# A change to a kernel

A Trainium2 kernel in raw Bass. Each change is traced through the code before it is run; then its result is given, and at the end why.

## The kernel

This version passes the check below. Parts that the changes do not touch are left out, as marked.

~~~python
from contextlib import ExitStack
import concourse.bass as bass
from concourse import mybir
from concourse.alu_op_type import AluOpType as ALU
F32 = mybir.dt.float32
BF16 = mybir.dt.bfloat16
F16 = mybir.dt.float16
I32 = mybir.dt.int32
U32 = mybir.dt.uint32
ACT = mybir.ActivationFunctionType
AX = mybir.AxisListType
P = 128
EPS_LN = 1e-5
class MambaSemaphores:
# ... lines 15 to 20 stand in the diff
        self.att_in = new("att_in")
        self.l0_in = new("l0_in")
        self.l1_in = new("l1_in")
        self.w1_in = new("w1_in")
        self.w2_in = new("w2_in")
# ... lines 26 to 29 left out
        self.wcv_made = new("wcv_made")
        self.dg_made = new("dg_made")
        self.var_made = new("var_made")
        self.rstd_made = new("rstd_made")
        self.dve_step = new("dve_step")
        self.ctxT_psum = new("ctxT_psum")
        self.ctxT_made = new("ctxT_made")
        self.wcT_psum = new("wcT_psum")
        self.wcT_made = new("wcT_made")
        self.xw_psum = new("xw_psum")
        self.xw_made = new("xw_made")
        self.a_made = new("a_made")
        self.conv_psum = new("conv_psum")
        self.th_made = new("th_made")
        self.u_made = new("u_made")
        self.xp_psum = new("xp_psum")
        self.hi_made = new("hi_made")
        self.dtl_made = new("dtl_made")
# ... lines 48 to 53 stand in the diff
        self.low_made = new("low_made")
        self.low_added = new("low_added")
        self.delta_made = new("delta_made")
        self.du_made = new("du_made")
        self.du2_made = new("du2_made")
        self.z_normed = new("z_normed")
        self.z_th = new("z_th")
        self.z_made = new("z_made")
        self.region_free = new("region_free")
# ... lines 63 to 128 left out
        self.qk_psum = new("qk_psum")
        self.qk_made = new("qk_made")
        self.e_psum = new("e_psum")
        self.e_copied = new("e_copied")
# ... lines 133 to 170 left out
        self.tiles = tiles
# ... lines 172 to 184 left out
def flamingo_two_layer_kernel(nc, io, out):
    B, L, DM = io["x"].shape
    DC = io["ctx_1024"].shape[2]
    DI = io["L0_xattn_in_proj_w"].shape[0]
    TAPS = io["L0_xattn_conv_w"].shape[1]
    DR = io["L0_xattn_dt_proj_w"].shape[1]
    DS = io["L0_xattn_A_log"].shape[1]
    E0, _, H0 = io["L0_ffn_rw1"].shape
# ... lines 193 to 195 left out
    T = B * L
    NT = T // P
    HH = H0 // 2
    TILES0 = (T * K0 + E0 * (P - 1)) // P
    TILES1 = (T * K1 + E1 * (P - 1)) // P
    CH = 2 * L
    NB = DS * 2
# ... lines 203 to 205 left out
    MAIN, MID, LATE = 18, 5, 7
# ... lines 207 to 211 left out
    with ExitStack() as stack:
        def sb(name, shape, dt=F32, on=stack):
            return on.enter_context(nc.sbuf_tensor(name, shape, dt))
        def semaphore(name):
            return stack.enter_context(nc.semaphore(name))
        bank = stack.enter_context(nc.psum_tensor("bank", [P, 8, 512], F32))
# ... lines 218 to 223 left out
        before = sb("before", [P, P], BF16)
# ... lines 225 to 231 left out
        minus_half = sb("minus_half", [P, NT])
# ... lines 233 to 236 left out
        xs = sb("xs", [P, NT, DM])
        ctxT = sb("ctxT", [P, B, TAPS - 1 + L])
        hg_moe = sb("hg_moe", [P, 2])
        stats = sb("stats", [P, NT, 6])
        meanvar = sb("meanvar", [P, NT, 2])
        vareps = sb("vareps", [P, NT])
        rstd = sb("rstd", [P, NT])
        std = sb("std", [P, NT])
# ... lines 245 to 248 left out
        wqkT = sb("wqkT", [P, 2, P])
        bqk = sb("bqk", [P, 2])
# ... lines 251 to 269 left out
        ln_v = sb("ln_v", [P, 4, CH], on=r1a)
        r1a.close()
        r1a = ExitStack()
        qT = sb("qT", [P, T], on=r1a)
        kT = sb("kT", [P, T], on=r1a)
# ... lines 275 to 286 left out
        r1.close()
        hold1 = sb("hold1", [P, E0 * 2 * H0])
        r2 = ExitStack()
# ... lines 290 to 295 stand in the diff
        hold2 = sb("hold2", [P, E0 * 2 * DM])
        r3 = ExitStack()
        cu = sb("cu", [P, 2, T], on=r3)
        delta = sb("delta", [P, 2, T], on=r3)
        du = sb("du", [P, 2, T], on=r3)
        sz = sb("sz", [P, NT, DM], on=r3)
        bcp = sb("bcp", [P, T], BF16, on=r3)
# ... lines 303 to 305 left out
        dtb = sb("dtb", [P, 2], on=r3)
        dsk = sb("dsk", [P, 2], on=r3)
        a_log = sb("a_log", [P, 2, DS], on=r3)
        a_exp = sb("a_exp", [P, 2, DS], on=r3)
        a_neg = sb("a_neg", [P, 2, DS], on=r3)
# ... lines 311 to 331 stand in the diff
        inflow = sb("inflow", [P, 2, 2, CH], on=r3b)
# ... lines 333 to 338 stand in the diff
        r3g = ExitStack()
        xn = sb("xn", [P, NT, DM], on=r3g)
# ... lines 341 to 395 left out
        att = sb("att", [P, 2 * B, L], on=r3)
        xg_extra = sb("xg_extra", [P, 2, DM], on=r3)
        r3.close()
        def flat(t, n, start=0):
            ap = t[:]
            if len(ap.shape) > 2:
                names = " ".join("abcde"[:len(ap.shape) - 1])
                ap = ap.rearrange(f"p {names} -> p ({names})")
            return ap[:, start:start + n]
        def cols(p):
            return slice(p * CH, (p + 1) * CH)
# ... lines 407 to 411 left out
        for i, (E, K, tiles, H) in enumerate(((E0, K0, TILES0, H0), (E1, K1, TILES1, H1))):
# ... lines 413 to 447 left out
        def slots_freed(ly, k):
            size = RINGS[ly.i]
            last = {n: max(t for t in range(ly.tiles) if t % size == n) for n in range(min(size, ly.tiles))}
            middle, late = range(MAIN, MAIN + MID), range(MAIN + MID, MAIN + MID + LATE)
# ... lines 452 to 488 left out
        def moe_norm(ly, j):
            return ly.i * NT + j + 1
# ... lines 491 to 496 stand in the diff
        COUNT_AT = ((7, NT * E0), (7, 0))
        BASE_BANK = ((5, 6, 3, 2), (5, 6, 3, 4))
# ... lines 499 to 502 left out
        MARK = 3.0e38
# ... lines 504 to 506 left out
        N_CONSTS = 20
        FILLS = 2 + -(-TILES0 // B) - (-TILES1 // B)
# ... lines 509 to 518 stand in the diff
                (dtb[:], io["L0_xattn_dt_proj_b"].rearrange("(h p) -> p h", p=P)),
                (dsk[:], io["L0_xattn_D"].rearrange("(h p) -> p h", p=P)),
                (a_log[:], io["L0_xattn_A_log"].rearrange("(h p) n -> p h n", p=P)),
            ):
                sp.dma_start(dst, src, allow_slow_non_contiguous=True).then_inc(s.mamba_in, 16)
            sp.dma_start(xs[:], io["x"].rearrange("b (s p) d -> p (b s) d", p=P)).then_inc(s.x_in, 16)
            for i, name in enumerate(("g_xattn", "g_ffn")):
                sp.dma_start(gates_raw[:, 2 * i:2 * i + 2], io[name].partition_broadcast(P)).then_inc(s.gates_in, 16)
            sp.dma_start(b1_rows[:], io["L0_ffn_rb1"]).then_inc(s.l0_in, 16)
# ... lines 528 to 530 left out
            ):
                sp.dma_start(dst, src, allow_slow_non_contiguous=True).then_inc(s.att_in, 16)
            quarter = E0 // 4
            def load_w1(q):
# ... lines 535 to 547 stand in the diff
                (sw1[:], io["L0_ffn_sw1"].rearrange("e (k p) h -> p (e k) h", p=P)),
                (sb1[:], io["L0_ffn_sb1"].rearrange("e (m p) -> p e m", p=HH)),
                (sw2[0:HH].rearrange("p e k d -> p (e k) d"), io["L0_ffn_sw2"].rearrange("e (k p) d -> p (e k) d", p=HH)),
                (sw2[HH:HH + 1, :, 1, :], io["L0_ffn_sb2"].unsqueeze(0)),
            ):
                sp.dma_start(dst, src, allow_slow_non_contiguous=True).then_inc(s.l0_in, 16)
# ... lines 554 to 557 left out
            ):
                sp.dma_start(dst, src).then_inc(s.l1_in, 16)
            sp.wait_ge(s.ctxT_made, 2)
            for rows in (xn_rows0, xn_rows1):
                sp.dma_start(rows[0:P, :], flat(ctxT, rows.shape[1])).then_inc(lp.filled, 16)
            fills = 2
            for rows in (y_rows0, y_rows1):
                for t in range(0, rows.shape[0] // P, B):
                    n = min(B, rows.shape[0] // P - t)
                    sp.dma_start(rows[t * P:(t + n) * P, :].rearrange("(t p) d -> p t d", p=P),
# ... lines 568 to 573 stand in the diff
            def store_weights(ly):
                sp.wait_ge(route.weights_made, ly.i + 1)
                sp.dma_start(ly.rows.rearrange("(j p) d -> p j d", p=P)[:, 1:, DM:], ly.above).then_inc(ly.s.xn_out, 16)
            for ly in layers:
                if ly.i == 0:
# ... lines 579 to 583 left out
                    sp.wait_ge(norm.early_xn_out, 16 * NT // 2)
                    sp.wait_ge(ly.s.sh_psum, NSH * 2)
                    load_w1(2)
                    sp.wait_ge(ly.s.base_psum, NT // 2)
# ... lines 588 to 592 left out
                if ly.i == 0:
                    sp.wait_ge(lp.filled, 16 * fills)
# ... lines 595 to 617 left out
        def _(pool):
# ... lines 619 to 643 left out
            const(pool.tensor_scalar(minus_tok[:], tokid[:, 1:], -1.0, None, ALU.mult))
            const(pool.memset(shTA[64:HH + 1], 1.0))
# ... lines 646 to 675 stand in the diff
                            pool.wait_ge(norm.early_var, 1)
                            pool.tensor_tensor(rstd[:, 0:NT // 2], vareps[:, 0:NT // 2], minus_half[:, 0:NT // 2],
# ... lines 678 to 680 left out
            pool.memset(shT_late[64:HH + 1], 1.0).then_inc(a.shT_ones, 1)
            for ly in layers:
# ... lines 683 to 711 left out
                for k in range(ly.K):
                    for j in range(NT):
# ... lines 714 to 716 left out
                        if k < ly.direct:
# ... lines 718 to 722 left out
                            pool.indirect_dma_start(xs[:, j, :], None, ly.y_rows, rows,
                                                    compute_op=ALU.add).then_inc(lp.acc_in[j], 16)
                        else:
# ... lines 726 to 729 left out
                            pool.wait_ge(lp.stored, last)
                            pool.indirect_dma_start(choice_slots(ly, k)[j], None, ly.y_rows, rows
# ... lines 732 to 789 stand in the diff
                if not (isinstance(t, int) and t < 2):
# ... lines 791 to 797 stand in the diff
                                   ACT.Exp, scale=a_of[:, h, bass.ds(m, 1), slot]).then_inc(s.decay_made, 1)
            act.wait_ge(s.region_free, 1)
            act.wait_ge(s.a_made, 2)
            def shared_hidden(n):
                em, c = n % 4, n // 4
                act.wait_ge(layers[0].s.sh_psum, n + 1)
                if c:
# ... lines 805 to 827 stand in the diff
                    act.wait_ge(norm.early_var, 2)
                    for j in (2 * (i - 7), 2 * (i - 7) + 1):
                        act.activation(xnA[:, j, :], xs[:, j, :], ACT.Identity, bias=shift0[:, j:j + 1],
                                       scale=rstd[:, j:j + 1]).then_inc(norm.normed, 1)
# ... lines 832 to 842 left out
            def deviation(n):
                j = norm_order[n - 1][1]
                act.wait_ge(norm.var_found, n)
                act.activation(std[:, j:j + 1], meanvar[:, j, 1:2], ACT.Sqrt, bias=eps[:]).then_inc(norm.std_found, 1)
# ... lines 847 to 855 left out
            def act_choice(ly, n):
# ... lines 857 to 860 left out
                act.activation(slot_hot[:, slot, :], iota_f[:], ACT.Abs, bias=ly.slot_f[:, j, k:k + 1],
                               scale=-1.0).then_inc(a.act_hot_made, 1)
                act.wait_ge(a.act_hot_made, 2 * n + 1)
                act.activation(slot_hot[:, slot, :], slot_hot[:, slot, :], ACT.Relu, bias=tokid[:, j + 1:j + 2],
                               scale=minus_tok[:, j:j + 1]).then_inc(a.act_hot_made, 1)
            for ly in layers:
# ... lines 867 to 940 left out
                for t in range(ly.tiles):
# ... lines 942 to 945 left out
                    if ly.i == 1:
# ... lines 947 to 949 left out
                        act.activation(gate_th[:, t % 2], bank[:, 2 + t % 2, 0:H1], ACT.Tanh,
                                       scale=0.5).then_inc(lp.gate_made, 1)
# ... lines 952 to 957 left out
        def _(pe):
            pe.wait_ge(s.consts, 2)
            pe.wait_ge(s.ctx_in, 16)
            for j in range(NT):
# ... lines 962 to 998 stand in the diff
                    pe.wait_ge(s.b_copied, t)
                pe.matmul(bank[:, 1], pick[:, bass.ds(m, 1), slot].to_broadcast([P, P]), bcp[:, cols(p)],
# ... lines 1001 to 1006 left out
            def ysum(p, t, slot, stop=False):
                for h in range(2):
# ... lines 1009 to 1018 stand in the diff
            def gated_back(p):
                pe.wait_ge(s.gated, 2 * p + 2)
                for b in range(2):
                    for lt in range(2):
                        for h in range(2):
# ... lines 1024 to 1035 stand in the diff
                    for k in range(2):
# ... lines 1037 to 1059 stand in the diff
                for k in range(2):
                    mm = pe.transpose(bank[:, 5 + j // 2, (j % 2 * 2 + k) * P:(j % 2 * 2 + k + 1) * P],
                                      xnA[:, j, k * P:(k + 1) * P], ident[:])
# ... lines 1063 to 1070 left out
            def hidden_half(n, k):
# ... lines 1072 to 1077 left out
                mm = pe.matmul(bank[0:HH, HIDDEN_BANK[n]], sw1[:, em // 2 * 2 + k, em % 2 * HH:(em % 2 + 1) * HH],
                               xnTA[:, k, :] if c == 0 else xnT[:, k, cols(1)], start=k == 0, stop=k == 1)
                if k == 1:
# ... lines 1081 to 1086 stand in the diff
            broadcast_c(0, DS - 1, DS // 2 - 1, 1)
            broadcast_b(1, DS, 0, 0)
            ysum(0, DS - 2, 0)
# ... lines 1090 to 1092 left out
            pe.wait_ge(a.e_copied, B)
# ... lines 1094 to 1165 left out
            for ly in layers:
# ... lines 1167 to 1296 left out
                def down(t, e):
# ... lines 1298 to 1300 left out
                    dst = bank[:, 6 + t % 2, 0:DM]
# ... lines 1302 to 1311 left out
                if ly.i == 0:
                    pe.wait_ge(s.w1_in, 64)
                    pe.wait_ge(s.w2_in, 80)
# ... lines 1315 to 1332 left out
        def _(dve):
            def link(ins):
                ins.then_inc(s.dve_step, 1)
# ... lines 1336 to 1356 stand in the diff
            link(ins)
            for j in range(NT):
# ... lines 1359 to 1364 stand in the diff
            dve.wait_ge(s.hcb_made, 1)
            def silu_u(q):
                p, h = q // 2, q % 2
                dve.wait_ge(s.th_made, q + 1)
                link(dve.tensor_scalar(cu[:, h, cols(p)], bank[:, CONV_BANK[q]], 0.5, hcb[:, h:h + 1],
# ... lines 1370 to 1394 stand in the diff
                dve.wait_ge(s.parts_made, 4 * p + 2)
# ... lines 1396 to 1428 stand in the diff
                    dve.wait_ge(s.inflow_made, 2 * t + h + 1)
                    if not (isinstance(t, int) and t < 1):
                        dve.wait_ge(s.prod_made, 2 * (t - 1) + h + 1)
                    dve.tensor_tensor_scan(state[:, h], bank[:, DECAY_BANK[h]],
                                           inflow[:, slot, h], 0.0, ALU.mult, ALU.add).then_inc(s.scanned, 1)
                for h in range(2):
                    if h == 0:
                        dve.wait_ge(s.c_bcast, t + 1)
                    dve.wait_ge(s.scanned, 2 * t + h + 1)
                    if not (isinstance(t, int) and t < 2):
                        dve.wait_ge(s.y_summed, 2 * (t - 2) + h + 1)
                    dve.tensor_tensor(prod[:, slot, h], state[:, h], bank[:, 3],
                                      ALU.mult).then_inc(s.prod_made, 1)
            dve.wait_ge(s.region_free, 1)
# ... lines 1443 to 1445 left out
            def mark(ins):
                ins.then_inc(s.dve_step, 1)
# ... lines 1448 to 1477 left out
            def take_logits(ly, j0, n, b):
                dve.tensor_tensor(ly.logits[:, j0:j0 + n, 0:ly.E],
                                  bank[:, b, 0:n * ly.E].rearrange("p (j e) -> p j e", e=ly.E),
                                  (rbias0, rbias1)[ly.i][:].unsqueeze(1).to_broadcast([P, n, ly.E]),
                                  ALU.add).then_inc(norm.taken, 1)
# ... lines 1483 to 1485 left out
            def find_top(ly, j0, n):
                for j in range(j0, j0 + n):
                    ins = dve.max(top[:, j, :], ly.logits[:, j, 0:ly.E])
                link(ins)
                link(dve.memset(top[:, j0:j0 + n, ly.K:], LOWEST))
            def choose(ly, j0, n):
                for j in range(j0, j0 + n):
                    ins = dve.match_replace(ly.cut[:, j, :], top[:, j, :], ly.logits[:, j, :], MARK)
# ... lines 1494 to 1497 left out
            def add_base(ly, j):
                dve.wait_ge(ly.s.base_psum, j // 2 * 2 + 2)
                dve.scalar_tensor_tensor(xs[:, j, :], bank[:, BASE_BANK[ly.i][j // 2], j % 2 * DM:(j % 2 + 1) * DM],
                                         hg_moe[:, ly.i:ly.i + 1], xs[:, j, :], ALU.mult, ALU.add
# ... lines 1502 to 1512 stand in the diff
                if i == 1:
                    gate(0)
# ... lines 1515 to 1520 left out
                if i == 4:
# ... lines 1522 to 1524 left out
                    dve.tensor_scalar(vareps[:, 0:NT // 2], meanvar[:, 0:NT // 2, 1], EPS_LN, None,
                                      ALU.add).then_inc(norm.early_var, 1)
                if i == 5:
                    early_shift()
            ly0, late = layers[0], NT // 2
# ... lines 1530 to 1614 left out
            for ly in layers:
# ... lines 1616 to 1625 left out
                E, K = ly.E, ly.K
# ... lines 1627 to 1739 left out
def kernel(**inputs):
# ... lines 1741 to 1744 left out
    arrays, io = {}, {}
    for name, value in inputs.items():
        value = _np.ascontiguousarray(value)
        arrays[f"in_{name}"] = value
        io[name] = nc.dram_tensor(f"in_{name}", value.shape, mybir.dt.from_np(value.dtype), kind="ExternalInput").ap()
# ... lines 1750 to 1753 left out
~~~

## The check

Each version is built for the chip and then run in the instruction-level simulator with its race detector on. The run must end, and the outputs must be finite and agree with the reference within bounds. A version can fail by a data race, a semaphore race, a deadlock, NaN or inf, wrong values, a read of memory that it has not written, or a refusal by the build. The simulator fills memory that was never written with NaN and refuses most reads of bytes that still belong to an earlier tile.

## Change 1, to the kernel above

~~~diff
--- before.py
+++ after.py
@@ -15,6 +15,7 @@
     def __init__(self, new):
         self.consts = new("consts")
         self.ctx_in = new("ctx_in")
+        self.w_in = new("w_in")
         self.mamba_in = new("mamba_in")
         self.gates_in = new("gates_in")
         self.x_in = new("x_in")
@@ -48,6 +49,7 @@
         self.parts_made = new("parts_made")
         self.dpre_psum = new("dpre_psum")
         self.abs_made = new("abs_made")
+        self.relu_made = new("relu_made")
         self.exp_made = new("exp_made")
         self.ln_made = new("ln_made")
         self.w_made_1 = new("w_made_1")
@@ -290,6 +292,12 @@
         w2 = sb("w2", [HH + 1, E0, 2, DM], on=r2)
         r2.close()
         r2 = ExitStack()
+        sb("w2_early", [P, E0 * 3 // 4, 2, DM], on=r2)
+        exp_v = sb("exp_v", [P, 4, CH], on=r2)
+        th = sb("th", [P, 2, CH], on=r2)
+        ln_late = sb("ln_late", [P, 2, CH], on=r2)
+        r2.close()
+        r2 = ExitStack()
         wgu = sb("wgu", [P, E1 * 2, 2, H1], on=r2)
         wd = sb("wd", [P, E1, DM], on=r2)
         r2.close()
@@ -311,21 +319,12 @@
         dg = sb("dg", [P, 2, P], on=r3)
         hg = sb("hg", [P, 1], on=r3)
         r3a = ExitStack()
-        r3f = ExitStack()
-        ctx_nat = sb("ctx_nat", [P, NT, DC], on=r3f)
-        wcv = sb("wcv", [P, 2, TAPS, DC], on=r3f)
-        r3f.close()
-        exp_v = sb("exp_v", [P, 4, CH], on=r3a)
+        ctx_nat = sb("ctx_nat", [P, NT, DC], on=r3a)
+        wcv = sb("wcv", [P, 2, TAPS, DC], on=r3a)
         wip = sb("wip", [P, 2, DC], on=r3a)
         wcT = sb("wcT", [P, TAPS, 2, P], on=r3a)
         xpw = sb("xpw", [DR + NB, DI], on=r3a)
         dtw = sb("dtw", [P, 2, DR], on=r3a)
-        wxT = sb("wxT", [P, 2, P], on=r3a)
-        dtpT = sb("dtpT", [DR, 2, P], on=r3a)
-        dtl = sb("dtl", [DR, T], on=r3a)
-        th = sb("th", [P, 2, CH], on=r3a)
-        part = sb("part", [P, CH], on=r3a)
-        part16 = sb("part16", [P, CH], BF16, on=r3a)
         r3a.close()
         r3b = ExitStack()
         b_sb = sb("b_sb", [P, 2, CH], on=r3b)
@@ -333,6 +332,12 @@
         state = sb("state", [P, 2, CH], on=r3b)
         prod = sb("prod", [P, 2, 2, CH], on=r3b)
         r3b.close()
+        sb("scan_hold", [P, 12, CH], on=r3)
+        part = sb("part", [P, CH], on=r3)
+        part16 = sb("part16", [P, CH], BF16, on=r3)
+        dtl = sb("dtl", [DR, CH], on=r3)
+        wxT = sb("wxT", [P, 2, P], on=r3)
+        dtpT = sb("dtpT", [DR, 2, P], on=r3)
         r3.close()
         r3 = ExitStack()
         attT = sb("attT", [P, B, 2, L], on=r3)
@@ -491,6 +496,8 @@
         def decay_of(h):
             return bank[:, DECAY_BANK[h]].rearrange("p (b l) -> p b l", b=2)
         CONV_BANK = (5, 6, 7, 0)
+        XP_BANK = (1, 7)
+        DT_BANK = (5, 6, 0, 7)
         Y_BANK = ((5, 6), (7, 0))
         LOGIT_BANKS = ((5, 3), (0, 0))
         RANK_AT = ((7, 0), (6, 0))
@@ -509,10 +516,13 @@
         block = stack.enter_context(nc.Block())
         @block.sync
         def _(sp):
-            sp.dma_start(ctx_nat[:], io["ctx_1024"].rearrange("b (s p) d -> p (b s) d", p=P)).then_inc(s.ctx_in, 16)
             for dst, src in (
                 (wip[:], io["L0_xattn_in_proj_w"].rearrange("(h p) d -> p h d", p=P)),
                 (cw[:], io["L0_xattn_conv_w"].rearrange("(h p) k -> p h k", p=P)),
+            ):
+                sp.dma_start(dst, src, allow_slow_non_contiguous=True).then_inc(s.w_in, 16)
+            sp.dma_start(ctx_nat[:], io["ctx_1024"].rearrange("b (s p) d -> p (b s) d", p=P)).then_inc(s.ctx_in, 16)
+            for dst, src in (
                 (cb[:], io["L0_xattn_conv_b"].rearrange("(h p) -> p h", p=P)),
                 (xpw[:], io["L0_xattn_x_proj_w"]),
                 (dtw[:], io["L0_xattn_dt_proj_w"].rearrange("(h p) r -> p h r", p=P)),
@@ -535,13 +545,15 @@
                 e = slice(q * quarter, (q + 1) * quarter)
                 sp.dma_start(w1[:, e].rearrange("p e k h -> p (e k) h"),
                              io["L0_ffn_rw1"][e].rearrange("e (k p) h -> p (e k) h", p=P)).then_inc(s.w1_in, 16)
+            def load_w2(q):
+                e = slice(q * quarter, (q + 1) * quarter)
+                sp.dma_start(w2[0:HH, e].rearrange("p e k d -> p (e k) d"),
+                             io["L0_ffn_rw2"][e].rearrange("e (k p) d -> p (e k) d", p=HH)).then_inc(s.w2_in, 16)
             for q in range(4):
-                e = slice(q * quarter, (q + 1) * quarter)
                 if q < 2:
                     load_w1(q)
-                sp.dma_start(w2[0:HH, e].rearrange("p e k d -> p (e k) d"),
-                             io["L0_ffn_rw2"][e].rearrange("e (k p) d -> p (e k) d", p=HH)).then_inc(s.w2_in, 16)
-            sp.dma_start(w2[HH:HH + 1, :, 1, :], io["L0_ffn_rb2"].unsqueeze(0)).then_inc(s.w2_in, 16)
+                if q < 3:
+                    load_w2(q)
             for dst, src in (
                 (router0[:], io["L0_ffn_router_w"].rearrange("(k p) e -> p k e", p=P)),
                 (rbias0[:], io["L0_ffn_router_b"].partition_broadcast(P)),
@@ -568,6 +580,9 @@
                                  ctxT[:, 0:n, TAPS - 1:]).then_inc(lp.filled, 16)
                     fills += 1
             assert fills == FILLS
+            sp.wait_ge(s.du_made, 4)
+            load_w2(3)
+            sp.dma_start(w2[HH:HH + 1, :, 1, :], io["L0_ffn_rb2"].unsqueeze(0)).then_inc(s.w2_in, 16)
             def store_normed(ly, j, src, stored):
                 sp.wait_ge(norm.normed, moe_norm(ly, j))
                 sp.dma_start(ly.rows[P + j * P:P + (j + 1) * P, 0:DM], src).then_inc(stored, 16)
@@ -646,30 +661,44 @@
             assert made[0] == N_CONSTS
             pool.wait_ge(s.var_made, 1)
             pool.tensor_tensor(rstd[:], vareps[:], minus_half[:], ALU.pow).then_inc(s.rstd_made, 1)
-            for q in range(4):
+            def low_part(q):
                 pool.wait_ge(s.w_made_1, q + 1)
                 pool.tensor_tensor(th[:, q % 2], exp_v[:, q], th[:, q % 2], ALU.subtract).then_inc(s.low_made, 1)
+            def late_softplus(i):
+                late = lambda t, q: t[:, q % 2, cols(1)]
+                if i in (7, 8):
+                    low_part(i - 5)
+                if i in (9, 10):
+                    q = i - 7
+                    pool.wait_ge(s.relu_made, q + 1)
+                    pool.wait_ge(s.low_made, q + 1)
+                    pool.tensor_tensor(late(delta, q), late(delta, q), th[:, q % 2], ALU.add).then_inc(s.low_added, 1)
+                if i in (11, 12):
+                    q = i - 9
+                    pool.wait_ge(s.ln_made, q + 1)
+                    pool.wait_ge(s.low_added, q + 1)
+                    pool.tensor_tensor(late(delta, q), late(delta, q), ln_late[:, q % 2], ALU.add).then_inc(s.delta_made, 1)
+                if i in (13, 14):
+                    q = i - 11
+                    pool.wait_ge(s.delta_made, q + 1)
+                    pool.tensor_tensor(late(du, q), late(delta, q), late(cu, q), ALU.mult).then_inc(s.du_made, 1)
+            for q in range(2):
+                low_part(q)
             def step(p, t, slot):
                 for h in range(2):
                     if h == 0:
                         pool.wait_ge(s.b_copied, t + 1)
-                    if not (isinstance(t, int) and t < 2):
+                    if t >= 2:
                         pool.wait_ge(s.scanned, 2 * (t - 2) + h + 1)
+                    if t in (0, DS):
+                        pool.wait_ge(s.du_made, 2 * p + h + 1)
                     pool.tensor_tensor(inflow[:, slot, h], du[:, h, cols(p)], b_sb[:, slot],
                                        ALU.mult).then_inc(s.inflow_made, 1)
-            for h in range(2):
-                pool.wait_ge(s.delta_made, h + 1)
-                pool.tensor_tensor(du[:, h, cols(0)], delta[:, h, cols(0)], cu[:, h, cols(0)],
-                                   ALU.mult).then_inc(s.du_made, 1)
-            pool.wait_ge(s.du_made, 2)
-            pool.wait_ge(s.region_free, 1)
             for p in range(2):
                 if p == 0:
-                    for i in range(2):
-                        step(p, i, i)
-                    with pool.Fori(1, DS // 2) as m:
-                        for i in range(2):
-                            step(p, 2 * m + i, i)
+                    for i in range(DS):
+                        step(p, i, i % 2)
+                        late_softplus(i)
                 else:
                     for i in range(DS):
                         if i == 6:
@@ -732,58 +761,61 @@
                                                     ).then_inc(lp.gathered[t % R], 16)
         @block.scalar
         def _(act):
+            act.wait_ge(s.consts, 4)
+            act.activation(std[:, 0:1], minus_half[:, 0:1], ACT.Tanh)
             for i in range(2):
-                if i == 0:
-                    act.wait_ge(s.consts, 3)
                 act.wait_ge(s.ctxT_psum, i + 1)
                 act.copy(ctxT[:, 2 * i:2 * i + 2, TAPS - 1:],
                          bank[:, i].rearrange("p (b l) -> p b l", b=2)).then_inc(s.ctxT_made, 1)
-            act.wait_ge(s.wcT_psum, 1)
-            act.copy(flat(wcT, CH), bank[:, 2]).then_inc(s.wcT_made, 1)
+            act.wait_ge(s.wcT_psum, 2)
+            act.wait_ge(s.wcT_made, 1)
+            act.copy(flat(wcT, CH, CH), bank[:, 3]).then_inc(s.wcT_made, 1)
             act.wait_ge(s.gates_in, 32)
             act.activation(gates[:], gates_raw[:], ACT.Tanh).then_inc(s.gates_made, 1)
+            act.wait_ge(s.mamba_in, 96)
+            act.activation(a_exp[:], a_log[:], ACT.Exp).then_inc(s.a_made, 1)
+            act.wait_ge(s.a_made, 1)
+            act.mul(a_neg[:], a_exp[:], -1.0).then_inc(s.a_made, 1)
             act.wait_ge(s.hcb_made, 1)
             def tanh_u(q):
                 h = q % 2
                 act.wait_ge(s.conv_psum, q + 1)
                 if q >= 2:
-                    act.wait_ge(s.u_made, q - 1)
+                    act.wait_ge(s.low_added, q - 1)
                 act.activation(th[:, h], bank[:, CONV_BANK[q]], ACT.Tanh, bias=hcb[:, h:h + 1],
                                scale=0.5).then_inc(s.th_made, 1)
             def tanh_z(i):
                 act.wait_ge(s.z_normed, 2 * i + 2)
                 act.activation(ln_v[:, i], flat(sz, CH, i * CH), ACT.Tanh, scale=0.5).then_inc(s.z_th, 1)
+            def projected(p):
+                act.wait_ge(s.xp_psum, p + 1)
+                act.copy(dtl[:], bank[0:DR, XP_BANK[p]]).then_inc(s.dtl_made, 1)
+                if p >= 1:
+                    act.wait_ge(s.parts_made, 4 * p)
+                act.copy(part16[:], bank[:, XP_BANK[p]]).then_inc(s.hi_made, 1)
+                act.copy(bcp[NB:2 * NB, cols(p)], bank[NB:2 * NB, XP_BANK[p]]).then_inc(s.hi_made, 1)
+            def falling_exp(q):
+                h = q % 2
+                act.wait_ge(s.dpre_psum, q + 1)
+                act.activation(exp_v[:, q], bank[:, DT_BANK[q]], ACT.Abs, bias=dtb[:, h:h + 1]).then_inc(s.abs_made, 1)
+                if q >= 2:
+                    act.activation(delta[:, h, cols(1)], bank[:, DT_BANK[q]], ACT.Relu,
+                                   bias=dtb[:, h:h + 1]).then_inc(s.relu_made, 1)
+                act.wait_ge(s.abs_made, q + 1)
+                act.activation(exp_v[:, q], exp_v[:, q], ACT.Exp, scale=-1.0).then_inc(s.exp_made, 1)
+            def log_of(q):
+                act.wait_ge(s.exp_made, q + 1)
+                act.activation((ln_v, ln_late)[q // 2][:, q % 2], exp_v[:, q], ACT.Ln, bias=1.0).then_inc(s.ln_made, 1)
             tanh_u(0)
             tanh_u(1)
             tanh_z(0)
             tanh_z(1)
-            tanh_u(2)
-            tanh_z(2)
-            tanh_z(3)
-            tanh_u(3)
-            for p in range(2):
-                act.wait_ge(s.xp_psum, p + 1)
-                act.copy(dtl[:, cols(p)], bank[0:DR, 1 + p]).then_inc(s.dtl_made, 1)
-                if p >= 1:
-                    act.wait_ge(s.parts_made, 4 * p)
-                act.copy(part16[:], bank[:, 1 + p]).then_inc(s.hi_made, 1)
-                act.copy(bcp[NB:2 * NB, cols(p)], bank[NB:2 * NB, 1 + p]).then_inc(s.hi_made, 1)
-                for q in (2 * p, 2 * p + 1):
-                    h = q % 2
-                    act.wait_ge(s.dpre_psum, q + 1)
-                    act.activation(exp_v[:, q], bank[:, CONV_BANK[q]], ACT.Abs, bias=dtb[:, h:h + 1]).then_inc(s.abs_made, 1)
-                    act.activation(delta[:, h, cols(p)], bank[:, CONV_BANK[q]], ACT.Relu,
-                                   bias=dtb[:, h:h + 1]).then_inc(s.abs_made, 1)
-                    act.wait_ge(s.abs_made, 2 * q + 2)
-                    act.activation(exp_v[:, q], exp_v[:, q], ACT.Exp, scale=-1.0).then_inc(s.exp_made, 1)
-            act.wait_ge(s.z_made, 4)
-            for q in range(4):
-                act.wait_ge(s.exp_made, q + 1)
-                act.activation(ln_v[:, q], exp_v[:, q], ACT.Ln, bias=1.0).then_inc(s.ln_made, 1)
-            act.wait_ge(s.mamba_in, 128)
-            act.activation(a_exp[:], a_log[:], ACT.Exp).then_inc(s.a_made, 1)
-            act.wait_ge(s.a_made, 1)
-            act.mul(a_neg[:], a_exp[:], -1.0).then_inc(s.a_made, 1)
+            projected(0)
+            falling_exp(0)
+            falling_exp(1)
+            act.wait_ge(s.z_made, 2)
+            log_of(0)
+            log_of(1)
             a_of = a_neg[:].rearrange("p h (m i) -> p h m i", i=2)
             def step(p, t, m, slot):
                 act.wait_ge(s.b_bcast, t + 1)
@@ -791,7 +823,9 @@
                     act.wait_ge(s.inflow_made, 2 * (t - 1))
                 act.copy(b_sb[:, slot], bank[:, 1]).then_inc(s.b_copied, 1)
                 for h in range(2):
-                    if not (isinstance(t, int) and t < 1):
+                    if t in (0, DS):
+                        act.wait_ge(s.delta_made, 2 * p + h + 1)
+                    if t >= 1:
                         act.wait_ge(s.scanned, 2 * (t - 1) + h + 1)
                     act.activation(decay_of(h)[:, :, 1:],
                                    delta[:, h, cols(p)].rearrange("p (b l) -> p b l", b=2)[:, :, 1:],
@@ -805,23 +839,35 @@
                     act.wait_ge(a.shT_ones, 1)
                 act.activation((shTA, shT_late)[c][0:HH, em], bank[0:HH, HIDDEN_BANK[n]], ACT.Relu,
                                bias=sb1[:, em // 2, em % 2:em % 2 + 1]).then_inc(layers[0].s.sh_made, 1)
-            for i in range(2):
-                step(0, i, 0, i)
-            for i in range(2, DS):
+            for i in range(DS):
                 step(0, i, i // 2, i % 2)
-                if i == 4:
+                if i == 0:
+                    tanh_u(2)
+                    tanh_u(3)
+                if i in (1, 2):
+                    tanh_z(1 + i)
+                if i == 3:
+                    projected(1)
+                if i in (5, 6):
+                    falling_exp(i - 3)
+                if i == 7:
+                    act.wait_ge(s.z_made, 4)
+                    log_of(2)
+                    log_of(3)
+                if i == 8:
                     act.wait_ge(a.wqkT_psum, 1)
                     act.copy(flat(wqkT, 2 * P), bank[:, 7, 0:2 * P]).then_inc(a.wqkT_made, 1)
                     act.copy(flat(router1, 2 * E1), bank[:, 7, 2 * P:2 * P + 2 * E1]).then_inc(a.wqkT_made, 1)
-                if 6 <= i < 10:
-                    c = i - 6
-                    act.wait_ge(a.qk_psum, c + 1)
-                    act.activation((qT, kT)[c // 2][:, cols(c % 2)], bank[:, (0, 7)[c % 2]], ACT.Identity,
-                                   bias=bqk[:, c // 2:c // 2 + 1]).then_inc(a.qk_made, 1)
-                if 10 <= i < 10 + B:
-                    b = i - 10
-                    act.wait_ge(a.e_psum, b + 1)
-                    act.copy(flat(att, 2 * L, b * 2 * L), bank[:, (0, 7)[b % 2]]).then_inc(a.e_copied, 1)
+                if i in (10, 11):
+                    for c in (2 * (i - 10), 2 * (i - 10) + 1):
+                        act.wait_ge(a.qk_psum, c + 1)
+                        act.activation((qT, kT)[c // 2][:, cols(c % 2)], bank[:, (0, 7)[c % 2]], ACT.Identity,
+                                       bias=bqk[:, c // 2:c // 2 + 1]).then_inc(a.qk_made, 1)
+                if i in (12, 13):
+                    act.wait_ge(s.low_made, 4)
+                    for b in (2 * (i - 12), 2 * (i - 12) + 1):
+                        act.wait_ge(a.e_psum, b + 1)
+                        act.copy(flat(att, 2 * L, b * 2 * L), bank[:, (0, 7)[b % 2]]).then_inc(a.e_copied, 1)
             for i in range(DS):
                 step(1, DS + i, i // 2, i % 2)
                 if i in (7, 8):
@@ -962,37 +1008,48 @@
                 mm = pe.transpose(bank[:, j // 4, (j % 4) * P:(j % 4 + 1) * P], ctx_nat[:, j, :], ident[:])
                 if j % 4 == 3:
                     mm.then_inc(s.ctxT_psum, 1)
-            pe.wait_ge(s.wcv_made, 2 * TAPS)
             for k in range(TAPS):
                 for h in range(2):
                     c = (k % 2) * 2 + h
+                    pe.wait_ge(s.wcv_made, 2 * k + h + 1)
                     mm = pe.transpose(bank[:, 2 + k // 2, c * P:(c + 1) * P], wcv[:, h, k, :], ident[:])
                 if k % 2 == 1:
                     mm.then_inc(s.wcT_psum, 1)
-            pe.wait_ge(s.mamba_in, 128)
+            def conv(q, taps):
+                p, h = q // 2, q % 2
+                for k in taps:
+                    mm = pe.matmul(bank[:, CONV_BANK[q]], wcT[:, k, h, :], ctxT[:, 2 * p:2 * p + 2, k:k + L],
+                                   start=k == 0, stop=k == TAPS - 1)
+                if taps[-1] == TAPS - 1:
+                    mm.then_inc(s.conv_psum, 1)
+            def projections(p):
+                pe.wait_ge(s.u_made, 2 * p + 2)
+                for h in range(2):
+                    mm = pe.matmul(bank[:, XP_BANK[p]], wxT[:, h, :], cu[:, h, cols(p)], start=h == 0, stop=h == 1)
+                mm.then_inc(s.xp_psum, 1)
+            def delta_in(q):
+                pe.wait_ge(s.dtl_made, q // 2 + 1)
+                pe.matmul(bank[:, DT_BANK[q]], dtpT[:, q % 2, :], dtl[:], start=True, stop=True).then_inc(s.dpre_psum, 1)
+            pe.wait_ge(s.ctxT_made, 1)
+            pe.wait_ge(s.wcT_made, 1)
+            conv(0, (0, 1))
+            pe.wait_ge(s.wcT_made, 2)
+            conv(0, (2, 3))
+            pe.wait_ge(s.mamba_in, 96)
             for h in range(2):
                 pe.transpose(bank[:, 4, h * (DR + NB):(h + 1) * (DR + NB)], xpw[:, h * P:(h + 1) * P],
                              ident[0:DR + NB, 0:DR + NB])
                 mm = pe.transpose(bank[0:DR, 4, (1 + h) * P:(2 + h) * P], dtw[:, h, :], ident[:])
             mm.then_inc(s.xw_psum, 1)
-            pe.wait_ge(s.wcT_made, 2)
+            conv(1, (0, 1, 2, 3))
             pe.wait_ge(s.ctxT_made, 2)
-            for q in range(4):
-                p, h = q // 2, q % 2
-                for k in range(TAPS):
-                    mm = pe.matmul(bank[:, CONV_BANK[q]], wcT[:, k, h, :], ctxT[:, 2 * p:2 * p + 2, k:k + L],
-                                   start=k == 0, stop=k == TAPS - 1)
-                mm.then_inc(s.conv_psum, 1)
+            conv(2, (0, 1))
             pe.wait_ge(s.xw_made, 6)
-            for p in range(2):
-                pe.wait_ge(s.u_made, 2 * p + 2)
-                for h in range(2):
-                    mm = pe.matmul(bank[:, 1 + p], wxT[:, h, :], cu[:, h, cols(p)], start=h == 0, stop=h == 1)
-                mm.then_inc(s.xp_psum, 1)
-                pe.wait_ge(s.dtl_made, p + 1)
-                for h in range(2):
-                    pe.matmul(bank[:, CONV_BANK[2 * p + h]], dtpT[:, h, :], dtl[:, cols(p)],
-                              start=True, stop=True).then_inc(s.dpre_psum, 1)
+            projections(0)
+            conv(2, (2, 3))
+            delta_in(0)
+            delta_in(1)
+            conv(3, (0, 1, 2, 3))
             pick = eye3[:].rearrange("k (m i) -> k m i", i=2)
             def broadcast_b(p, t, m, slot):
                 if not (isinstance(t, int) and t < 1):
@@ -1009,10 +1066,6 @@
                     pe.wait_ge(s.prod_made, 2 * t + h + 1)
                     pe.matmul(bank[:, Y_BANK[p][h]], ident[:], prod[:, slot, h], start=False,
                               stop=stop).then_inc(s.y_summed, 1)
-            pe.wait_ge(s.dg_made, 2)
-            pe.wait_ge(s.abs_made, 8)
-            pe.wait_ge(s.hi_made, 4)
-            pe.wait_ge(s.parts_made, 8)
             def start_y(p):
                 for h in range(2):
                     pe.matmul(bank[:, Y_BANK[p][h]], dg[:, h, :], cu[:, h, cols(p)], start=True, stop=False)
@@ -1024,12 +1077,19 @@
                             mm = pe.transpose(bank[:, Y_BANK[p][b], lt * DM + h * P:lt * DM + (h + 1) * P],
                                               sz[:, 4 * p + 2 * b + h, lt * P:(lt + 1) * P], ident[:])
                     mm.then_inc(s.mix_psum, 1)
-            start_y(0)
+            pe.wait_ge(s.hi_made, 2)
+            pe.wait_ge(s.parts_made, 4)
             broadcast_b(0, 0, 0, 0)
             broadcast_c(0, 0, 0, 0)
+            pe.wait_ge(s.dg_made, 2)
+            pe.wait_ge(s.abs_made, 2)
+            pe.wait_ge(s.relu_made, 2)
+            start_y(0)
             broadcast_b(0, 1, 0, 1)
             def attention_matrices(i):
-                if i == 3:
+                if i == 7:
+                    pe.wait_ge(s.abs_made, 4)
+                    pe.wait_ge(s.relu_made, 4)
                     pe.wait_ge(s.att_in, 80)
                     for c, w in enumerate((wq, wk)):
                         pe.transpose(bank[:, 7, c * P:(c + 1) * P], w[:], ident[:])
@@ -1037,23 +1097,32 @@
                         mm = pe.transpose(bank[:, 7, 2 * P + k * E1:2 * P + (k + 1) * E1], wr_rows[:, k * P:(k + 1) * P],
                                           ident[0:E1, 0:E1])
                     mm.then_inc(a.wqkT_psum, 1)
-                if 5 <= i < 9:
-                    c = i - 5
+                if i in (9, 10):
                     pe.wait_ge(a.wqkT_made, 2)
-                    if c >= 2:
-                        pe.wait_ge(a.qk_made, c - 1)
-                    p = c % 2
-                    pe.matmul(bank[:, (0, 7)[c % 2]], wqkT[:, c // 2, :], ctxT[:, 2 * p:2 * p + 2, TAPS - 1:],
-                              start=True, stop=True).then_inc(a.qk_psum, 1)
-                if 9 <= i < 9 + B:
-                    b = i - 9
+                    for c in (2 * (i - 9), 2 * (i - 9) + 1):
+                        if c >= 2:
+                            pe.wait_ge(a.qk_made, c - 1)
+                        p = c % 2
+                        pe.matmul(bank[:, (0, 7)[c % 2]], wqkT[:, c // 2, :], ctxT[:, 2 * p:2 * p + 2, TAPS - 1:],
+                                  start=True, stop=True).then_inc(a.qk_psum, 1)
+                if i in (11, 12):
                     pe.wait_ge(a.qk_made, 4)
-                    if b >= 2:
-                        pe.wait_ge(a.e_copied, b - 1)
-                    for n in (2 * b, 2 * b + 1):
-                        mm = pe.matmul(bank[:, (0, 7)[b % 2], n % 2 * L:(n % 2 + 1) * L], qT[:, n * P:(n + 1) * P],
-                                       kT[:, b * L:(b + 1) * L], start=True, stop=True)
-                    mm.then_inc(a.e_psum, 1)
+                    for b in (2 * (i - 11), 2 * (i - 11) + 1):
+                        if b >= 2:
+                            pe.wait_ge(a.e_copied, b - 1)
+                        for n in (2 * b, 2 * b + 1):
+                            mm = pe.matmul(bank[:, (0, 7)[b % 2], n % 2 * L:(n % 2 + 1) * L], qT[:, n * P:(n + 1) * P],
+                                           kT[:, b * L:(b + 1) * L], start=True, stop=True)
+                        mm.then_inc(a.e_psum, 1)
+            def late_channels(i):
+                if i == 2:
+                    projections(1)
+                if i == 3:
+                    delta_in(2)
+                if i == 5:
+                    pe.wait_ge(s.hi_made, 4)
+                    pe.wait_ge(s.parts_made, 8)
+                    delta_in(3)
             def early_turn(n):
                 pe.wait_ge(norm.normed, n)
                 j = n - 1
@@ -1081,6 +1150,7 @@
                     mm.then_inc(ls.sh_psum, 1)
             for i in range(DS - 2):
                 broadcast_b(0, i + 2, (i + 2) // 2, i % 2)
+                late_channels(i)
                 attention_matrices(i)
                 broadcast_c(0, i + 1, (i + 1) // 2, 1 - i % 2)
                 ysum(0, i, i % 2)
@@ -1336,21 +1406,16 @@
                 steps[0] += 1
                 dve.wait_ge(s.dve_step, steps[0])
             steps = [0]
-            dve.wait_ge(s.mamba_in, 128)
-            for h in range(2):
-                for k in range(TAPS):
+            dve.wait_ge(s.w_in, 32)
+            for k in range(TAPS):
+                for h in range(2):
                     dve.tensor_scalar(wcv[:, h, k, :], wip[:, h, :], cw[:, h, k:k + 1], None,
                                       ALU.mult).then_inc(s.wcv_made, 1)
+            dve.memset(wxT[:, :, DR:NB], 0.0).then_inc(s.xw_made, 1)
+            dve.wait_ge(s.wcT_psum, 1)
+            dve.tensor_copy(flat(wcT, CH), bank[:, 2]).then_inc(s.wcT_made, 1)
+            dve.wait_ge(s.mamba_in, 96)
             dve.tensor_scalar(hcb[:], cb[:], 0.5, None, ALU.mult).then_inc(s.hcb_made, 1)
-            dve.memset(wxT[:, :, DR:NB], 0.0).then_inc(s.xw_made, 1)
-            dve.wait_ge(s.wcT_psum, 2)
-            dve.tensor_copy(flat(wcT, CH, CH), bank[:, 3]).then_inc(s.wcT_made, 1)
-            dve.wait_ge(s.xw_psum, 1)
-            xw = bank[:, 4, 0:2 * (DR + NB)].rearrange("p (h c) -> p h c", h=2)
-            for r in range(1, 4):
-                dve.tensor_copy(wxT[:, :, r * NB:(r + 1) * NB], xw[:, :, DR:]).then_inc(s.xw_made, 1)
-            dve.tensor_copy(wxT[:, :, 0:DR], xw[:, :, 0:DR]).then_inc(s.xw_made, 1)
-            dve.tensor_copy(dtpT[:], bank[0:DR, 4, P:3 * P].rearrange("p (h c) -> p h c", h=2)).then_inc(s.xw_made, 1)
             dve.wait_ge(s.x_in, 16)
             for j in range(NT):
                 ins = dve.bn_stats(stats[:, j, :], xs[:, j, :])
@@ -1359,6 +1424,17 @@
                 ins = dve.bn_aggr(meanvar[:, j, :], stats[:, j, :])
             link(ins)
             dve.tensor_scalar(vareps[:], meanvar[:, :, 1], EPS_LN, None, ALU.add).then_inc(s.var_made, 1)
+            dve.wait_ge(s.xw_psum, 1)
+            xw = bank[:, 4, 0:2 * (DR + NB)].rearrange("p (h c) -> p h c", h=2)
+            for r in range(1, 4):
+                dve.tensor_copy(wxT[:, :, r * NB:(r + 1) * NB], xw[:, :, DR:]).then_inc(s.xw_made, 1)
+            dve.tensor_copy(wxT[:, :, 0:DR], xw[:, :, 0:DR]).then_inc(s.xw_made, 1)
+            dve.tensor_copy(dtpT[:], bank[0:DR, 4, P:3 * P].rearrange("p (h c) -> p h c", h=2)).then_inc(s.xw_made, 1)
+            dve.wait_ge(s.wcT_made, 1)
+            dve.wait_ge(s.xw_made, 6)
+            for h in range(2):
+                ins = dve.memset(decay_of(h)[:, :, 0:1], 0.0)
+            ins.then_inc(s.region_free, 1)
             dve.wait_ge(s.consts, 2)
             for h in range(2):
                 dve.tensor_scalar(dg[:, h, :], ident[:], dsk[:, h:h + 1], None, ALU.mult).then_inc(s.dg_made, 1)
@@ -1370,25 +1446,18 @@
                                        ALU.mult, ALU.add))
                 dve.scalar_tensor_tensor(cu[:, h, cols(p)], th[:, h], 1.0, cu[:, h, cols(p)],
                                          ALU.add, ALU.mult).then_inc(s.u_made, 1)
+            def norm_z(tiles):
+                dve.wait_ge(s.rstd_made, 1)
+                for j in tiles:
+                    dve.tensor_scalar(sz[:, j, :], xs[:, j, :], meanvar[:, j, 0:1], rstd[:, j:j + 1],
+                                      ALU.subtract, ALU.mult).then_inc(s.z_normed, 1)
             def silu_z(i):
                 dve.wait_ge(s.z_th, i + 1)
                 dve.scalar_tensor_tensor(flat(sz, CH, i * CH), ln_v[:, i], 1.0, flat(sz, CH, i * CH),
                                          ALU.add, ALU.mult).then_inc(s.z_made, 1)
-            silu_u(0)
-            dve.wait_ge(s.rstd_made, 1)
-            for j in range(NT):
-                dve.tensor_scalar(sz[:, j, :], xs[:, j, :], meanvar[:, j, 0:1], rstd[:, j:j + 1],
-                                  ALU.subtract, ALU.mult).then_inc(s.z_normed, 1)
-            silu_u(1)
-            silu_z(0)
-            silu_z(1)
-            silu_u(2)
-            silu_z(2)
-            silu_z(3)
-            silu_u(3)
-            for p in range(2):
+            def split_parts(p):
                 dve.wait_ge(s.hi_made, 2 * p + 2)
-                ps = bank[:, 1 + p]
+                ps = bank[:, XP_BANK[p]]
                 second, third = slice(2 * NB, 3 * NB), slice(3 * NB, P)
                 dve.tensor_tensor(bcp[second, cols(p)], ps[second], part16[second], ALU.subtract).then_inc(s.parts_made, 1)
                 dve.tensor_tensor(part[third], ps[third], part16[third], ALU.subtract).then_inc(s.parts_made, 1)
@@ -1396,33 +1465,33 @@
                 dve.tensor_copy(part16[third], part[third]).then_inc(s.parts_made, 1)
                 dve.wait_ge(s.parts_made, 4 * p + 3)
                 dve.tensor_tensor(bcp[third, cols(p)], part[third], part16[third], ALU.subtract).then_inc(s.parts_made, 1)
-            def softplus_part(q):
-                return delta[:, q % 2, cols(q // 2)]
-            for q in range(5):
-                if q < 4:
-                    dve.wait_ge(s.exp_made, q + 1)
-                    if q >= 2:
-                        dve.wait_ge(s.low_added, q - 1)
-                    dve.tensor_scalar(th[:, q % 2], exp_v[:, q], 1.0, -1.0, ALU.add, ALU.add).then_inc(s.w_made_1, 1)
-                if q >= 1:
-                    dve.wait_ge(s.low_made, q)
-                    d = softplus_part(q - 1)
-                    dve.tensor_tensor(d, d, th[:, (q - 1) % 2], ALU.add).then_inc(s.low_added, 1)
-            for q in range(5):
-                if q < 4:
-                    dve.wait_ge(s.ln_made, q + 1)
-                    dve.wait_ge(s.low_added, q + 1)
-                    d = softplus_part(q)
-                    dve.tensor_tensor(d, d, ln_v[:, q], ALU.add).then_inc(s.delta_made, 1)
-                if q >= 3:
-                    h, part_of = (q - 1) % 2, cols((q - 1) // 2)
-                    dve.wait_ge(s.delta_made, q)
-                    dve.tensor_tensor(du[:, h, part_of], delta[:, h, part_of], cu[:, h, part_of],
-                                      ALU.mult).then_inc(s.du2_made, 1)
-            dve.wait_ge(s.du2_made, 2)
+            def high_part(q):
+                dve.wait_ge(s.exp_made, q + 1)
+                if q >= 2:
+                    dve.wait_ge(s.u_made, q + 1)
+                dve.tensor_scalar(th[:, q % 2], exp_v[:, q], 1.0, -1.0, ALU.add, ALU.add).then_inc(s.w_made_1, 1)
+            silu_u(0)
+            norm_z(range(4))
+            silu_u(1)
+            norm_z(range(4, NT))
+            for i in range(2):
+                silu_z(i)
+            split_parts(0)
             for h in range(2):
-                ins = dve.memset(decay_of(h)[:, :, 0:1], 0.0)
-            ins.then_inc(s.region_free, 1)
+                high_part(h)
+                dve.wait_ge(s.abs_made, h + 1)
+                dve.tensor_scalar(delta[:, h, cols(0)], bank[:, DT_BANK[h]], dtb[:, h:h + 1], 0.0,
+                                  ALU.add, ALU.max).then_inc(s.relu_made, 1)
+            for h in range(2):
+                d = delta[:, h, cols(0)]
+                dve.wait_ge(s.low_made, h + 1)
+                dve.wait_ge(s.relu_made, h + 1)
+                dve.tensor_tensor(d, d, th[:, h], ALU.add).then_inc(s.low_added, 1)
+                dve.wait_ge(s.ln_made, h + 1)
+                dve.wait_ge(s.low_added, h + 1)
+                dve.tensor_tensor(d, d, ln_v[:, h], ALU.add).then_inc(s.delta_made, 1)
+                dve.wait_ge(s.delta_made, h + 1)
+                dve.tensor_tensor(du[:, h, cols(0)], d, cu[:, h, cols(0)], ALU.mult).then_inc(s.du_made, 1)
             def step(p, t, slot):
                 for h in range(2):
                     dve.wait_ge(s.decay_made, 2 * t + h + 1)
@@ -1502,11 +1571,18 @@
                                          ).then_inc(ly.s.based, 1)
             for g in range(2):
                 dve.tensor_scalar(hg_moe[:, g:g + 1], gates[:, 2 + g:3 + g], 0.5, None, ALU.mult)
-            for i in range(2):
-                step(0, i, i)
-            with dve.Fori(1, DS // 2) as m:
-                for i in range(2):
-                    step(0, 2 * m + i, i)
+            for i in range(DS):
+                step(0, i, i % 2)
+                if i == 0:
+                    silu_u(2)
+                    silu_u(3)
+                if i == 3:
+                    split_parts(1)
+                if i == 4:
+                    silu_z(2)
+                    silu_z(3)
+                if i in (5, 6):
+                    high_part(i - 3)
             early = range(NT // 2)
             for i in range(DS):
                 step(1, DS + i, i % 2)
~~~

### Trace

1. Hunks in order.
 - Semaphores: adds `w_in` and `relu_made`.
 - r2 layout: `w2_early`, `exp_v`, `th`, `ln_late` overlaid on w2's span.
 - r3 layout: `ctx_nat`, `wcv` now precede `wip`, `wcT`, `xpw`, `dtw` in r3a. `scan_hold` [P,12,CH] covers r3b, then `part`, `part16`, `dtl` (now CH wide), `wxT`, `dtpT`.
 - Banks: `XP_BANK` (1,7) and `DT_BANK` (5,6,0,7).
 - SP: wip/cw moved to `w_in`; w2 quarter 3 and the rb2 row after `du_made` 4.
 - Pool: low parts 2,3 and the late softplus inside pass 0; Fori unrolled.
 - ACT: dummy Tanh, new prologue, second-half work inside pass 0, attention copies moved.
 - PE: conv split, `late_channels`, attention at i=7, 9..12.
 - DVE: reordered prologue, `split_parts`, `high_part`, second half inside pass 0.

2. DMA counts. wip and cw give `w_in` 32. cb, xpw, dtw, dtb, dsk, a_log give six times 16 = 96, which matches every `mamba_in, 96`. w2: three early, one late, plus rb2, so 80, as `pe.wait_ge(s.w2_in, 80)` asks.

3. Sizes. The 4-way slices and `cols` fit DS=16, NB=32, L=256, CH=512, NT=8, DM=256, B=4. r3b is b_sb 4096, inflow 8192, state 4096, prod 8192 = 24576 bytes = 12·512·4, so `scan_hold` matches it. The tail adds 2048+1024+2048+1024+1024 = 7168 bytes. `att` (8 KiB) and `xg_extra` (2 KiB) come later in the other r3 layout. `att` was already written during pass 0, so it has to start past r3b; its end then exceeds the new tail's end, and r3 does not grow overall.

4. Do `exp_v`, `th`, `ln_late` (8192+4096+4096 = 16384) fit in w2's last quarter? That quarter is E0/4·2·256·4 = 512·E0 bytes: exact at E0=32. E0 is not printed. The reload waits `du_made` 4, whose chain runs back through `delta_made`, `ln_made`, `low_added`, `low_made`, so all readers are done.

5. r3b over r3a. `inflow` lies on wcv, wip and the front of wcT; `state` on wcT's end and xpw. Can conv(3) still be reading wcT when Pool writes inflow? Pool waits `b_copied` 1, ACT's copy waits `b_bcast` 1, and `broadcast_b(0, 0, 0, 0)` follows conv(3) on PE, where matmuls complete in program order. Closed. `b_sb` on ctx_nat closes by the same chain.

6. wcT_made has two producers. ACT waits `wcT_made, 1` before its own copy, so the first increment is DVE's bank 2 copy and PE's wait for 1 is unambiguous. DVE memsets the decay banks after `wcT_made, 1` and `xw_made, 6` (1+3+1+1 = 6). DECAY_BANK is not printed; with banks 0, 1, 3, 5, 6, 7 otherwise used, 2 and 4 remain, and both have been read out.

7. Prologue banks. conv(0) uses bank 5 and ctxT 0:2 after `ctxT_made` 1; conv(2) and conv(3) come after `ctxT_made` 2, so bank 0 is free. projections(0) writes bank 1 after the same wait. It sits between conv(2)'s tap pairs, but in another bank, so bank 7's accumulation group keeps its bits. delta_in(0), (1) write banks 5, 6 after `dtl_made` 1, which follows `u_made` 2. DVE's relu on bank 5 waits `abs_made` h+1, so ACT's Abs and DVE never share the bank. start_y(0) waits abs 2 and relu 2.

8. Prologue order. ACT: ctxT, wcT, gates, a_neg, tanh_u 0 and 1, tanh_z 0 and 1, projected(0), exps, `z_made` 2, logs. DVE: silu_u(0), z tiles 0..3, silu_u(1), z tiles 4..7, silu_z 0 and 1, split_parts(0), high parts. tanh_z(0) needs `z_normed` 2, tanh_z(1) needs 4. DVE's `hi_made` 2 comes after ACT's tanh_z(1), which does not wait for DVE further on. No cycle.

9. Pass 0, second half. i=0: ACT tanh_u(2) waits `low_added` 1, DVE's last read of th[:,0]; silu_u(2) and (3) follow step 0, giving `u_made` 4. PE i=2: broadcast_b(4) waits `b_copied` 4, the start of ACT step 3; projections(1) writes bank 7, free by `u_made` 4. ACT i=3 projected(1) waits `xp_psum` 2, reachable. It overwrites dtl; PE's delta_in(1) precedes projections(1), so that read is complete. part16 is guarded by `parts_made` 4.

10. PE i=3: delta_in(2) into bank 0 after `dtl_made` 2. PE i=5: broadcast_b(7) needs ACT step 6's copy, then hi 4 and parts 8 (DVE i=3), then delta_in(3) into bank 7. ACT i=5 falling_exp(2) has `dpre_psum` 3; i=6 falling_exp(3) needs 4, produced after `b_copied` 7, which step 6 has already given. DVE i=6 high_part(3) waits `exp_made` 4; PE reaches it without DVE's later work. No cycle.

11. th in the second half. high_part(2) waits `u_made` 3 and `exp_made` 3. Pool low_part(2) at i=7 waits `w_made_1` 3 (DVE i=5), and i=8 waits 4 (DVE i=6). Adds at 9, 10 wait relu 3, 4; ln adds at 11, 12; du at 13, 14. Steps DS wait `du_made` 3, 4 on Pool and `delta_made` 3, 4 on ACT. The shared counters relu, low_added, delta and du take their DVE increments 1, 2 before any of 3, 4 can start, because step 0 needs `delta_made` and `du_made`. All Pool operands are SBUF.

12. ln_v: log_of(0), (1) overwrite slots 0, 1 after `z_made` 2. tanh_z(2), (3) use slots 2, 3. qT/kT over ln_v are first written by ACT at i=10, after its `z_made` 4 wait at i=7. The ln reads were closed by `delta_made` 2 at step 0.

13. Attention. PE i=7 (after `b_copied` 9, ACT step 8's copy) waits abs 4, relu 4, then writes bank 7; ACT copies at i=8. PE i=9 makes c=0,1, ACT i=10 takes them; PE i=10 waits qk_made 1, 2 and ACT i=11 takes 3, 4. PE i=11, 12 and ACT i=12, 13 pair likewise. PE's loop ends at i=13, so all are issued. ACT's `low_made` 4 is met at Pool i=8.

14. The tail: part, dtl, wxT, dtpT are last read by PE i=2 or i=5 or DVE i=3, before att is written at i=12. Does any buffer filled at the start, such as shTA's ones, lie under the roughly 4 KiB that the tail gained over old r3a? Those layout lines are left out.

15. Dummy Tanh reads `minus_half` after `consts` 4. The order of the constants is left out; raising the wait from 3 to 4 fits a fourth constant, but is not proof. std is later rewritten by ACT itself.

16. pass 1's bcp cols(1): PE waited hi 4 and parts 8 at i=5. The removed Pool wait on `region_free` is replaced by step 5's chain, since ACT waits it before step 0.

17. Weighing: no printed line yields a fault. The riskiest new access is `th`/`ln_late` inside w2's last quarter, closed by `sp.wait_ge(s.du_made, 4)`. Left over are the unseen E0, the constant order and the overlays. The forecast is a pass.

Verdict before the run: it passes the check (chance of passing: 72 in 100).

### Result

The version passed the check. It also gave the right result on a Trainium2 chip.

## Why change 1 passed

A near version failed with a semaphore race:

~~~text
SemaphoreRace: Activation (I-2295) increments semaphore 123:wcT_made from 1 to 2 and is not ordered after PE (I-4696)'s wait for it >= 1, which can be met by DVE (I-10078) (incremented it to 1) and also by this update: on hardware the wait may pass after either.
~~~

From that version to this one:

~~~diff
--- before.py
+++ after.py
@@ -769,4 +769,5 @@
                          bank[:, i].rearrange("p (b l) -> p b l", b=2)).then_inc(s.ctxT_made, 1)
             act.wait_ge(s.wcT_psum, 2)
+            act.wait_ge(s.wcT_made, 1)
             act.copy(flat(wcT, CH, CH), bank[:, 3]).then_inc(s.wcT_made, 1)
             act.wait_ge(s.gates_in, 32)
@@ -1430,4 +1431,6 @@
             dve.tensor_copy(wxT[:, :, 0:DR], xw[:, :, 0:DR]).then_inc(s.xw_made, 1)
             dve.tensor_copy(dtpT[:], bank[0:DR, 4, P:3 * P].rearrange("p (h c) -> p h c", h=2)).then_inc(s.xw_made, 1)
+            dve.wait_ge(s.wcT_made, 1)
+            dve.wait_ge(s.xw_made, 6)
             for h in range(2):
                 ins = dve.memset(decay_of(h)[:, :, 0:1], 0.0)
~~~

The place that broke in the near version is the new split wait on `wcT_made`. PE now starts with `pe.wait_ge(s.wcT_made, 1)` and then `conv(0, (0, 1))`. Those taps read the first CH elements of `wcT`, which DVE copies from bank 2. ACT copies the other half from bank 3 and increments the same semaphore. A count of 1 does not say which half is ready unless the producers are ordered.

The line `act.wait_ge(s.wcT_made, 1)`, placed before ACT's copy, orders them. Initially only DVE's copy can raise the count to 1, and ACT can only raise it to 2. PE's second wait, for 2, then means that both halves are written before `conv(0, (2, 3))`.

The near version lacked that line and had only `act.wait_ge(s.wcT_psum, 2)` there. It also lacked DVE's two waits before the `decay_of(h)` memsets, but those hold back only DVE, after its own copy, so they cannot order ACT's increment. The message names ACT's increment from 1 to 2, DVE's to 1 and PE's wait for at least 1, which either could meet. If ACT came first, taps 0 and 1 could be read before DVE wrote them; that order was not run. The rule, that a wait must not be open to different increments, comes from the check and the message. In the kernel before the change, PE waited only for the full count of 2, so the order of the two copies did not matter.

The trace in hindsight. The forecast was right. Step 6 decided it: ACT waits for DVE's increment, so PE's wait for 1 has one source. Step 17 nevertheless ranks `th`/`ln_late` as the riskiest access; the near run shows that the `wcT_made` order was a real risk. Steps 4, 6, 14 and 15 rested partly on left-out lines: E0, `DECAY_BANK`, the overlays under the tail, and the order of the constants. The passing run shows no fault from any of them in this version, without printing their values.

To carry over. When a consumer's wait for the full count of a semaphore with two producing engines is split into partial waits, check that each increment that a partial wait does not count is ordered after the increments that it counts or after the wait itself, so that each partial count can come from one increment only.
